# A change to a kernel

A Trainium2 kernel in Tile for eight cores. Each change is traced through the code before it is run; then its result is given, and at the end why.

## The inputs

From the reference program:

~~~python
kernel_name = 'mk_adj_preln_d4_adj_r2_a4d994'
~~~

The reference program's inputs, by name, type and shape, before any split over the cores:

~~~text
x: bfloat16 [16, 512, 128]
adj: bfloat16 [512, 512]
L0_gnn_alpha_train: bfloat16 [512]
L0_gnn_w: bfloat16 [128, 128]
L0_gnn_d: bfloat16 [128]
L0_gnn_fc_in_w: bfloat16 [128, 128]
L0_gnn_fc_in_b: bfloat16 [128]
L1_gnn_W: bfloat16 [128, 128]
L1_gnn_b_lin: bfloat16 [128]
L1_gnn_b: bfloat16 [128]
L2_gnn_W1: bfloat16 [256, 128]
L2_gnn_b1: bfloat16 [256]
L2_gnn_g1: bfloat16 [256]
L2_gnn_be1: bfloat16 [256]
L2_gnn_W2: bfloat16 [128, 256]
L2_gnn_b2: bfloat16 [128]
L2_gnn_g2: bfloat16 [128]
L2_gnn_be2: bfloat16 [128]
L3_gnn_Wg0: bfloat16 [128, 128]
L3_gnn_bg0: bfloat16 [128]
L3_gnn_Wg1: bfloat16 [128, 128]
L3_gnn_bg1: bfloat16 [128]
L3_gnn_Wih: bfloat16 [4, 512, 128]
L3_gnn_Whh: bfloat16 [4, 512, 128]
L3_gnn_bih: bfloat16 [4, 512]
L3_gnn_bhh: bfloat16 [4, 512]
~~~

## The kernel

This version passes the check below.

~~~python
from contextlib import ExitStack
from math import comb
import concourse.bass as bass
from concourse import mybir
from concourse.masks import make_identity
from concourse.kernels.custom_comms.mesh import tile_mesh_allgather_device
BF = mybir.dt.bfloat16
F32 = mybir.dt.float32
AF = mybir.ActivationFunctionType
OP = mybir.AluOpType
P = 128
GROUPS = [list(range(8))]
DT = 0.125
C0 = 0.8125
def input_shard_spec():
    return {"x": (("core_a", "core_b", "hbm"), None, None)}
class _View:
    def __init__(self, buf, path=()):
        self.buf, self.path = buf, path
    def __getitem__(self, key):
        return _View(self.buf, self.path + (("__getitem__", (key,), {}),))
    def __getattr__(self, name):
        if name.startswith("_"):
            raise AttributeError(name)
        return lambda *a, **k: _View(self.buf, self.path + ((name, a, k),))
    def on(self, ap):
        for name, a, k in self.path:
            ap = getattr(ap, name)(*a, **k)
        return ap
class _Buf:
    def __init__(self, tag, slots, index):
        self.tag, self.slots, self.index = tag, slots, index
        self.ops, self.left, self.slot, self.end = [], 0, None, 0.0
    def view(self):
        return _View(self)
class _Slot:
    def __init__(self, ap):
        self.ap, self.buf, self.free, self.acc, self.psum = ap, None, 0.0, {}, "PSUM" in str(ap.space)
class _Op:
    __slots__ = ("eng", "fn", "args", "kw", "dur", "lat", "deps", "succ", "bufs", "prio", "wait", "start", "end", "idx", "bytes", "alts", "at", "cols")
class _Eng:
    def __init__(self, prog, key, real):
        self._p, self._k, self._r = prog, key, real
    def __getattr__(self, name):
        def call(*a, **k):
            return self._p.add(self._k, getattr(self._r, name), name, a, k)
        return call
class Program:
    LAT = {"V": 132.0, "A": 142.0, "T": 198.0, "G": 135.0, "S": 0.0}
    COLD = 5000.0
    FREE = {"V": 1200.0, "A": 1400.0, "G": 200.0, "T": 0.0, "S": 0.0}
    def __init__(self, nc):
        self.nc, self.ops, self.hist, self.tags = nc, [], {}, {}
        self.V, self.A, self.G = _Eng(self, "V", nc.vector), _Eng(self, "A", nc.scalar), _Eng(self, "G", nc.gpsimd)
        self.T, self.S = _Eng(self, "T", nc.tensor), _Eng(self, "S", nc.sync)
    def rot(self, tag, slots):
        lst = self.tags.setdefault(tag, [])
        b = _Buf(tag, slots, len(lst))
        lst.append(b)
        return b.view()
    @staticmethod
    def _is_ap(x):
        return isinstance(x, _View) or (hasattr(x, "tensor") and hasattr(x, "offset"))
    def _region(self, x):
        if isinstance(x, _View):
            key, ap = id(x.buf), x.on(x.buf.slots[0].ap)
        else:
            key, ap = None, x
        dims = [(int(s), int(n)) for s, n in ap.ap]
        if key is None:
            key = ap.tensor.name
        n = 1
        for _, c in dims[1:]:
            n *= c
        off = ap.offset
        if not isinstance(off, int):
            mask = -1
        else:
            off = off % dims[0][0] if dims[0][0] else off
            mask = 1
            for s, c in reversed(dims[1:]):
                if s == 0 or c == 1:
                    continue
                m, have = mask, 1
                while have < c:
                    step = min(have, c - have)
                    m |= m << (s * step)
                    have += step
                mask = m
            mask <<= off
        return key, mask, n, str(ap.dtype), "PSUM" in str(ap.space)
    def add(self, eng, fn, name, a, k, dur=None, lat=None, reads=None, writes=None, after=()):
        k = dict(k)
        after = tuple(after) + tuple(k.pop("after", ()))
        if writes is None:
            outs = [v for kk, v in k.items() if kk in ("out", "accum_out") and v is not None]
            ins = [v for kk, v in k.items() if kk not in ("out", "accum_out") and self._is_ap(v)]
            rest = [v for v in a if self._is_ap(v)]
            if "out" not in k:
                outs.append(rest.pop(0))
            ins += rest
        else:
            outs, ins = writes, reads
        op = _Op()
        op.eng, op.fn, op.args, op.kw, op.idx = eng, fn, a, k, len(self.ops)
        op.deps, op.succ, op.bufs = {}, [], []
        op.bytes, op.cols = 0, 0
        dram = [x for x in outs + ins if not isinstance(x, _View) and "DRAM" in str(x.space)]
        for x in dram:
            op.bytes = 2
            for _, c in x.ap:
                op.bytes *= int(c)
        outs, ins = ([x for x in q if not any(x is y for y in dram)] for q in (outs, ins))
        ro, ri = [self._region(x) for x in outs], [self._region(x) for x in ins]
        marks = [(r[0], -1 if r[4] else r[1], False) for r in ri] + [(r[0], r[1], True) for r in ro]
        op.dur = dur if dur is not None else self._cost(eng, name, k, ro, ri, op)
        op.lat = lat if lat is not None else self.LAT[eng]
        op.alts, op.start = {eng: (fn, op.dur)}, 0.0
        for o in after:
            self._dep(op, o)
        for x in list(outs) + list(ins):
            if isinstance(x, _View) and x.buf not in op.bufs:
                op.bufs.append(x.buf)
                if eng == "T" and x is outs[0]:
                    last = next((o for o in reversed(x.buf.ops) if o.eng == "T"), None)
                    if last is not None:
                        self._dep(op, last)
                x.buf.ops.append(op)
        for key, m, wr in marks:
            keep = []
            for o, om, ow in self.hist.setdefault(key, []):
                if (wr or ow) and (m & om) and o is not op:
                    self._dep(op, o)
                    if wr and om >= 0 and m >= 0 and not (om & ~m):
                        continue
                keep.append((o, om, ow))
            keep.append((op, m, wr))
            self.hist[key] = keep
        self.ops.append(op)
        return op
    def flex(self, outs, ins, alts):
        e0 = min(alts, key=lambda e: alts[e][1])
        op = self.add(e0, alts[e0][0], "flex", tuple(outs) + tuple(ins), {}, dur=alts[e0][1], reads=list(ins), writes=list(outs))
        op.alts = dict(alts)
        return op
    @staticmethod
    def _dep(op, o):
        if o not in op.deps:
            op.deps[o] = True
            o.succ.append(op)
    def _cost(self, eng, name, k, ro, ri, op):
        n = max([r[2] for r in ro[:1] + ri] or [1])
        b16 = all("16" in r[3] for r in ro[:1] + ri)
        psum = any(r[4] for r in ro[:1] + ri)
        ptr = sum(1 for kk in ("scale", "bias", "scalar", "scalar1", "scalar2") if self._is_ap(k.get(kk)))
        if eng == "A":
            table = 42 if len(op.args) > 2 and any(q in str(op.args[2]) for q in ("Exp", "Ln", "Sig", "Tanh")) else 0
            return 51 + table + n / 1.2 + 93 * ptr + (93 if k.get("accum_out") is not None else 0)
        if eng == "T":
            n = op.cols = ro[0][2]
            f32 = any("32" in r[3] for r in ri)
            return max(28.0, n / 1.85) * (4 if f32 else 1)
        if eng == "S":
            return 60.0
        if eng == "G":
            if name == "memset":
                return 30 + n * 0.85
            return 172 + 2.5 * n if "scalar" in name else 102 + 2.18 * n
        if name == "bn_aggr":
            return 81.0
        if name in ("tensor_copy", "tensor_scalar", "tensor_scalar_mul", "tensor_scalar_max", "tensor_scalar_add"):
            nn = ro[0][2]
            rate = (2 if b16 else 1) if psum else (4 if b16 else 2)
            ptr = max(ptr, 0)
            return 69 + nn / 0.96 / rate + 60 * ptr
        if name.startswith("tensor_") and name != "tensor_tensor_reduce":
            return 69 + n / 0.96 / (2 if b16 and not psum else 1)
        if name == "memset":
            return 20 + n * 0.5
        if name == "bn_stats":
            return 69 + n / 0.96
        return 75 + n / 0.96 + 60 * ptr
    def _pass(self, key, slack, back=False):
        ops = self.ops
        pred = (lambda o: o.succ) if back else (lambda o: o.deps)
        succ = (lambda o: o.deps) if back else (lambda o: o.succ)
        nxt = {t: 0 for t in self.tags}
        for lst in self.tags.values():
            for b in lst:
                b.left, b.slot, b.end = len(b.ops), None, 0.0
                for s in b.slots:
                    s.buf, s.free, s.acc = None, 0.0, {}
        free = dict(self.FREE) if not back else {e: 0.0 for e in "VAGTS"}
        dma_free = 0.0
        ready = {e: [] for e in "VAGTS"}
        for op in ops:
            op.wait, op.at = len(pred(op)), {}
            if not op.wait:
                op.at = {e: 0.0 for e in op.alts}
                for e in op.alts:
                    ready[e].append(op)
        def buf_time(op, e):
            t, seen = 0.0, {}
            if back:
                return t
            for b in op.bufs:
                if b.slot is None:
                    i = nxt[b.tag] + seen.get(b.tag, 0)
                    if b.index != i:
                        return None
                    seen[b.tag] = seen.get(b.tag, 0) + 1
                    cand = [s.free for s in b.slots if s.buf is None]
                    if not cand:
                        return None
                    t = max(t, min(cand))
                elif b.slot.psum:
                    for f, x in b.slot.acc.items():
                        if f != e:
                            t = max(t, x)
            return t
        left = len(ops)
        while left:
            best = None
            for e in "VAGTS":
                cands = []
                for op in ready[e]:
                    bt = buf_time(op, e)
                    if bt is None:
                        continue
                    t = max(free[e], op.at[e], bt)
                    if len(op.alts) > 1:
                        fin = t + op.alts[e][1]
                        if any(max(free[f], op.at[f], bt) + op.alts[f][1] < fin - 1 for f in op.alts if f != e):
                            continue
                    cands.append((t, op))
                if not cands:
                    continue
                t0 = min(c[0] for c in cands)
                t, op = min((c for c in cands if c[0] <= t0 + slack), key=lambda c: (key[c[1].idx], c[1].idx))
                if best is None or t < best[0]:
                    best = (t, op, e)
            if best is None:
                raise RuntimeError("no order: " + repr([(o.idx, e, [(b.tag, b.index, nxt[b.tag]) for b in o.bufs if b.slot is None])
                                                        for e in ready for o in ready[e]][:12]))
            t, op, e = best
            for f in op.alts:
                ready[f].remove(op)
            if not back:
                op.eng = e
                op.fn, op.dur = op.alts[e]
                if len(op.alts) > 1:
                    op.lat = self.LAT[e]
                for b in op.bufs:
                    if b.slot is None:
                        b.slot = min((s for s in b.slots if s.buf is None), key=lambda s: s.free)
                        b.slot.buf, b.slot.acc = b, {}
                        nxt[b.tag] += 1
            dur = op.alts[e][1]
            if e == "T" and t < self.COLD and not back:
                dur *= 1.6
            op.start, op.end = t, t + dur
            free[e] = op.end
            if e == "S":
                if back:
                    op.end += 2000 + max(50.0, op.bytes / 330.0)
                else:
                    dma_free = max(dma_free, op.end + 1000) + max(50.0, op.bytes / 330.0)
                    op.end = dma_free + 950
            left -= 1
            if not back:
                for b in op.bufs:
                    b.left -= 1
                    b.end = max(b.end, op.end + self.LAT[e])
                    b.slot.acc[e] = op.end + self.LAT[e]
                    if not b.left:
                        b.slot.buf, b.slot.free = None, b.end
            for s in succ(op):
                for f in s.alts:
                    lat = s.lat if back else op.lat
                    if f == e and e in "TG":
                        lat = 0.0
                    s.at[f] = max(s.at.get(f, 0.0), op.end + lat)
                s.wait -= 1
                if not s.wait:
                    for f in s.alts:
                        ready[f].append(s)
        return max(o.end for o in ops)
    def order(self, slack=60.0, rounds=6):
        ops = self.ops
        best, key = None, {o.idx: float(o.idx) for o in ops}
        for _ in range(rounds):
            span = self._pass(key, slack)
            got = [(o.start, o.idx, o.eng, [(b, b.slot) for b in o.bufs]) for o in ops]
            if best is None or span < best[0]:
                best = (span, got)
            back = {o.idx: -o.end for o in ops}
            full = self._pass(back, slack, back=True)
            key = {o.idx: full - o.end for o in ops}
        self.makespan = best[0]
        for start, idx, eng, bufs in best[1]:
            op = ops[idx]
            op.start, op.eng = start, eng
            op.fn = op.alts[eng][0]
            for b, s in bufs:
                b.slot = s
        return sorted(ops, key=lambda o: (o.start, o.idx))
    def emit(self, order, filler=None, cols=128):
        have, last = 0.0, 1700.0
        def real(x):
            return x.on(x.buf.slot.ap) if isinstance(x, _View) else x
        for op in order:
            if op.eng == "T" and filler is not None:
                gap = op.start - last
                n = int(min((op.start * 1.3 - have) / cols, (gap - 40) / (cols / (1.9 if op.start > self.COLD else 1.2))))
                for _ in range(max(n, 0)):
                    filler()
                    have += cols
                have = max(have, op.start * 1.3 - 1200) + op.cols
                last = op.start + op.dur
            op.fn(*[real(x) for x in op.args], **{kk: real(v) for kk, v in op.kw.items()})
def kernel(tc, ins, outs):
    with ExitStack() as es, tc.manual_schedule():
        prog = Program(tc.nc)
        filler = _body(es, tc, prog, {k: v[:] for k, v in ins.items()}, outs[0][:])
        order = prog.order()
        prog.emit(order, filler)
def _body(es, tc, prog, ins, out):
    nc = tc.nc
    V, A, G, T, S = prog.V, prog.A, prog.G, prog.T, prog.S
    cst = es.enter_context(tc.sbuf_pool(name="cst", bufs=1))
    psp = es.enter_context(tc.psum_pool(name="ps", bufs=1))
    def ct(shape, dt=BF, name=None):
        return cst.tile(shape, dt, name=name)
    slots = {}
    def rt(name, shape, dt=F32, bufs=3):
        if name not in slots:
            slots[name] = [_Slot(ct(shape, dt, "%s_%d" % (name, i))[:]) for i in range(bufs)]
        return prog.rot(name, slots[name])
    shared = {}
    def big(key, name, shape, dt=BF):
        if key not in shared:
            shared[key] = [_Slot(ct([P, 1024], F32, "big_" + key)[:])]
        v = prog.rot("big_" + key, shared[key])
        n = shape[1:]
        if dt == BF:
            v = v.bitcast(BF)
        names = "abcd"[:len(n)]
        if len(n) > 1:
            v = v.rearrange("p (%s) -> p %s" % (" ".join(names), " ".join(names)), **dict(zip(names, n)))
        return v
    ba = [_Slot(psp.tile([P, 512], F32, name="ba%d" % i)[:]) for i in range(3)]
    bs = [_Slot(psp.tile([P, 512], F32, name="bs%d" % i)[:]) for i in range(2)]
    bt = [_Slot(psp.tile([P, 512], F32, name="bt%d" % i)[:]) for i in range(2)]
    warm = psp.tile([P, 512], F32, name="warm")
    fill = ct([P, P], BF, "fill")
    V.memset(fill[:], 0.0)
    banks = {"a": ba, "s": bs, "w": bs, "tp": bt, "gA": ba, "gB": bs + bt[1:], "ptr": bt[:1]}
    def bank(tag):
        v = prog.rot(tag, banks[tag])
        return v.bitcast(BF)[:, 0:512] if tag in ("tp", "ptr") else v
    def tV(n, rate=1, ptr=0):
        return 69 + n / 0.96 / rate + 60 * ptr
    def tA(n, ptr=0):
        return 51 + n / 1.2 + 93 * ptr
    def evac(dst, src, n, rate=1):
        return prog.flex([dst], [src], {
            "V": (lambda d, s: nc.vector.tensor_copy(out=d, in_=s), tV(n, rate)),
            "A": (lambda d, s: nc.scalar.copy(d, s), tA(n))})
    def evac_relu(dst, src, n, rate=1):
        return prog.flex([dst], [src], {
            "V": (lambda d, s: nc.vector.tensor_scalar_max(d, s, 0.0), tV(n, rate)),
            "A": (lambda d, s: nc.scalar.activation(d, s, AF.Relu), tA(n))})
    def affine(dst, src, r, nb, n, relu, rate=2):
        def on_v(d, s, r_, b_):
            nc.vector.tensor_scalar(out=d, in0=s, scalar1=r_, scalar2=b_, op0=OP.mult, op1=OP.add)
            if relu:
                nc.vector.tensor_scalar_max(d, d, 0.0)
        prog.flex([dst], [src, r, nb], {
            "V": (on_v, tV(n, rate, 2) + (tV(n, 4) + 70 if relu else 0)),
            "A": (lambda d, s, r_, b_: nc.scalar.activation(d, s, AF.Relu if relu else AF.Identity, bias=b_, scale=r_), tA(n, 2))})
    nc.scalar.preload_act_table_set("natural_log_exp_and_others")
    pid = nc.vector.partition_id()
    def load(name, shape, src):
        t = ct(shape, BF, name)
        S.dma_start(out=t[:], in_=src)
        return t
    x0 = ct([P, 2, 4, P], BF, "x0")
    xv = ins["x"].rearrange("b (p j) d -> p b j d", j=4)
    adj = ct([P, 4, 512], BF, "adj")
    av = ins["adj"].rearrange("(p j) m -> p j m", j=4)
    S.dma_start(out=x0[:, 0], in_=xv[:, 0])
    alpha = load("alpha", [P, 4], ins["L0_gnn_alpha_train"].rearrange("(p j) -> p j", j=4))
    w0 = load("w0", [P, P], ins["L0_gnn_w"])
    S.dma_start(out=x0[:, 1], in_=xv[:, 1])
    dcol = load("dcol", [P, 1], ins["L0_gnn_d"].rearrange("(k p) -> p k", p=P))
    for h in range(2):
        S.dma_start(out=adj[:, 2 * h:2 * h + 2], in_=av[:, 2 * h:2 * h + 2])
    fcw = load("fcw", [P, P], ins["L0_gnn_fc_in_w"])
    fcb = load("fcb", [P, 1], ins["L0_gnn_fc_in_b"].rearrange("(k p) -> p k", p=P))
    ident = ct([P, P], BF, "ident")
    identf = ct([P, P], F32, "identf")
    for t in (ident, identf):
        prog.add("G", lambda ap: make_identity(nc, ap), "ident", (t[:],), {}, dur=600.0, reads=[], writes=[t[:]])
    idc = ct([P, P], F32, "idc")
    G.tensor_scalar_mul(idc[:], identf[:], C0)
    idd = ct([P, P], BF, "idd")
    G.tensor_scalar_mul(idd[:], identf[:], DT)
    eps = ct([P, 1], F32, "eps")
    V.memset(eps[:], 1e-5)
    zero3 = ct([P, 4], BF, "zero3")
    V.memset(zero3[:], 0.0)
    f0 = ct([P, 4, 260], BF, "f0")
    V.memset(f0[:, :, 256:257], 1.0)
    def const(shape, name, val=0.0, dt=BF):
        t = ct(shape, dt, name)
        G.memset(t[:], val)
        return t
    brw = const([P, P], "brw")
    g9 = const([P, P], "g9")
    t1a = const([P, 2, 3], "t1a", 1.0, F32)
    t2a = const([P, 1, 3], "t2a", 1.0, F32)
    bg0 = const([P, P], "bg0")
    bg1 = const([P, P], "bg1")
    ones = const([P, 512], "ones", 1.0)
    s9T = const([P, 512], "s9T")
    rrow = const([P, 512], "rrow")
    bl = const([P, 4, 4, P], "bl")
    def row(r):
        return r.rearrange("(o p) -> o p", o=1)
    def col(name, n=1):
        return load("c_" + name, [P, n], ins[name].rearrange("(k p) -> p k", p=P))
    w1l = load("w1l", [P, P], ins["L1_gnn_W"])
    blin = col("L1_gnn_b_lin")
    S.dma_start(out=brw[0:1, :], in_=row(ins["L1_gnn_b"]))
    S.dma_start(out=brw[1:2, :], in_=row(ins["L1_gnn_b_lin"]))
    W1n = load("W1n", [P, 2, P], ins["L2_gnn_W1"].rearrange("(h p) d -> p h d", p=P))
    W2n = load("W2n", [P, 256], ins["L2_gnn_W2"])
    g1 = col("L2_gnn_g1", 2)
    be1 = col("L2_gnn_be1", 2)
    g2 = col("L2_gnn_g2")
    be2 = col("L2_gnn_be2")
    wg0 = load("wg0", [P, P], ins["L3_gnn_Wg0"])
    wg1 = load("wg1", [P, P], ins["L3_gnn_Wg1"])
    S.dma_start(out=bg0[0:1, :], in_=row(ins["L3_gnn_bg0"]))
    S.dma_start(out=bg1[0:1, :], in_=row(ins["L3_gnn_bg1"]))
    wihn = load("wihn", [P, 4, 4, P], ins["L3_gnn_Wih"].rearrange("p (g r) d -> r p g d", r=P))
    whhn = load("whhn", [P, 4, 4, P], ins["L3_gnn_Whh"].rearrange("p (g r) d -> r p g d", r=P))
    S.dma_start(out=bl[0:1], in_=ins["L3_gnn_bih"].rearrange("(o p) (g r) -> o p g r", o=1, r=P))
    S.dma_start(out=bl[1:2], in_=ins["L3_gnn_bhh"].rearrange("(o p) (g r) -> o p g r", o=1, r=P))
    def gather(dst, src, pattern, dur):
        prog.add("G", lambda d, s: tile_mesh_allgather_device(tc, d, s, pattern, replica_groups=GROUPS), "gather",
                 (dst, src), {}, dur=dur, lat=150.0, reads=[src], writes=[dst])
    def ln_stats(srcs, nm, post=None):
        n = len(srcs)
        st = rt("lnst" + nm, [P, n, 6], bufs=4)
        mv = rt("lnmv" + nm, [P, n, 2], bufs=4)
        lv, r, nb = (rt("ln" + q + nm, [P, n], bufs=4) for q in "lrn")
        for j in range(n):
            V.bn_stats(out=st[:, j], in_=srcs[j])
        for j in range(n):
            V.bn_aggr(out=mv[:, j], in_=st[:, j])
        A.activation(lv[:], mv[:, :, 1], AF.Ln, bias=eps[:, 0:1])
        A.activation(r[:], lv[:], AF.Exp, scale=-0.5)
        if post is not None:
            r2 = rt("lnq" + nm, [P, n], bufs=4)
            V.tensor_mul(r2[:], r[:], post)
            r = r2
        V.scalar_tensor_tensor(out=nb[:], in0=mv[:, :, 0], scalar=-1.0, in1=r[:], op0=OP.mult, op1=OP.mult)
        return r, nb
    def ln_apply(dst, src, st, j, relu=True, rate=2):
        r, nb = st
        affine(dst, src, r[:, j:j + 1], nb[:, j:j + 1], P, relu, rate)
    adjk = adj[:].rearrange("p j (q k) -> p j k q", k=4)
    a_t = ct([P, 4], F32, "a_t")
    c_t = ct([P, 4], F32, "c_t")
    ea = ct([P, 4], F32, "ea")
    A.activation(ea[:], alpha[:], AF.Exp, scale=-1.0)
    V.tensor_scalar(out=ea[:], in0=ea[:], scalar1=2.0 / DT, scalar2=2.0 / DT, op0=OP.mult, op1=OP.add)
    V.reciprocal(a_t[:], ea[:])
    V.tensor_scalar(out=c_t[:], in0=a_t[:], scalar1=-1.0, scalar2=1.0 - DT - C0, op0=OP.mult, op1=OP.add)
    pt = bank("tp")
    T.transpose(pt[:, 0:P], w0[:], ident[:])
    wT = ct([P, P], BF, "wT")
    evac(wT[:], pt[:, 0:P], P, 2)
    dcl = ct([P, 1], F32, "dcl")
    V.tensor_scalar(out=dcl[:], in0=dcol[:], scalar1=0.0, scalar2=1.0, op0=OP.max, op1=OP.min)
    wTd = ct([P, P], BF, "wTd")
    V.tensor_scalar_mul(wTd[:], wT[:], dcl[:, 0:1])
    pw = bank("w")
    T.matmul(pw[:, 0:P], lhsT=wT[:], rhs=wTd[:], start=True, stop=True)
    PW = big("c", "PW", [P, 8, P], F32)
    V.scalar_tensor_tensor(out=PW[:, 0], in0=pw[:, 0:P], scalar=DT, in1=idc[:], op0=OP.mult, op1=OP.add)
    Mn = big("m", "Mn", [P, 4, 512])
    MT = big("t", "MT", [P, 4, 512])
    Mnk = Mn[:].rearrange("p j (q k) -> p j k q", k=4)
    for j in range(4):
        prog.flex([Mn[:, j]], [adj[:, j], a_t[:, j:j + 1]], {
            "V": (lambda d, s, a: nc.vector.tensor_scalar_mul(d, s, a), tV(512, 4, 1)),
            "A": (lambda d, s, a: nc.scalar.activation(d, s, AF.Copy, scale=a), tA(512, 1)),
            "G": (lambda d, s, a: nc.gpsimd.tensor_scalar_mul(d, s, a), 1530.0)})
        V.scalar_tensor_tensor(out=Mnk[:, j, j], in0=ident[:], scalar=c_t[:, j:j + 1], in1=Mnk[:, j, j],
                               op0=OP.mult, op1=OP.add)
    st0 = [ln_stats([x0[:, b, j] for j in range(4)], "A") for b in range(2)]
    for j in range(4):
        for b in range(2):
            ln_apply(f0[:, j, b * P:(b + 1) * P], x0[:, b, j], st0[b], j, rate=4)
    def mat_T(dst, src_k, j):
        pt = bank("tp")
        for k in range(4):
            T.transpose(pt[:, k * P:(k + 1) * P], src_k(k), ident[:])
        evac(dst[:, :, j * P:(j + 1) * P], pt[:].rearrange("p (k q) -> p k q", k=4), 512, 2)
    for j in range(4):
        mat_T(MT, lambda k, j=j: Mnk[:, j, k], j)
    z1 = ct([P, 4, 260], BF, "z1")
    def z1_tile(t):
        pz = bank("a")
        for k in range(4):
            T.matmul(pz[:, 0:257], lhsT=MT[:, k, t * P:(t + 1) * P], rhs=f0[:, k, 0:257], start=(k == 0), stop=(k == 3))
        evac(z1[:, t, 0:257], pz[:, 0:257], 257)
    b1s, b2s, b3s = (ct([P, 4, 64], BF, "b%ds" % i) for i in (1, 2, 3))
    V.tensor_copy(b1s[:], MT[:, :, bass.ds(pid * 64, 64)])
    z1_tile(0)
    for src, dst in ((b1s, b2s), (b2s, b3s)):
        pb = bank("s")
        for kk in range(4):
            for j in range(4):
                T.matmul(pb[:, kk * 64:(kk + 1) * 64], lhsT=Mnk[:, j, kk], rhs=src[:, j], start=(j == 0), stop=(j == 3))
        evac(dst[:], pb[:, 0:256].rearrange("p (k s) -> p k s", k=4), 256)
    M3 = ct([P, 4, 512], BF, "M3")
    gather(M3[:].rearrange("p k (r s) -> p k r s", r=8), b3s[:], "R p k s -> S p k R s", 2600.0)
    for t in range(1, 4):
        z1_tile(t)
    def trans(dst, srcs):
        pt = bank("tp")
        for j in range(4):
            T.transpose(pt[:, j * P:(j + 1) * P], srcs(j), ident[:])
        evac(dst, pt[:], 512, 2)
    f0T, z1T, z2T = (ct([P, 2, 512], BF, n) for n in ("f0T", "z1T", "z2T"))
    for b in range(2):
        trans(f0T[:, b], lambda j, b=b: f0[:, j, b * P:(b + 1) * P])
    for b in range(2):
        trans(z1T[:, b], lambda j, b=b: z1[:, j, b * P:(b + 1) * P])
    def wpow(m, n0, n1):
        pw = bank("w")
        T.matmul(pw[:, 0:(n1 - n0) * P], lhsT=PW[:, m], rhs=PW[:, 0:n1 - n0], start=True, stop=True)
        evac(PW[:, n0:n1], pw[:, 0:(n1 - n0) * P], (n1 - n0) * P)
    wpow(0, 1, 2)
    wpow(1, 2, 4)
    ImW = ct([P, P], BF, "ImW")
    V.tensor_tensor(out=ImW[:], in0=identf[:], in1=PW[:, 0], op=OP.subtract)
    Gm = ct([P, 9, P], BF, "Gm")
    pt = bank("tp")
    T.transpose(pt[:, 0:P], fcw[:], ident[:])
    evac(Gm[:, 8], pt[:, 0:P], P, 2)
    PWb = ct([P, 8, P], BF, "PWb")
    FP = big("d", "FP", [P, 8, P], F32)
    def fp_half(h):
        for m in range(4 * h, 4 * h + 4):
            c = float(comb(8, m + 1))
            prog.flex([PWb[:, m]], [PW[:, m]], {
                "V": (lambda d, s, c=c: nc.vector.tensor_scalar_mul(d, s, c), tV(P, 2)),
                "G": (lambda d, s, c=c: nc.gpsimd.tensor_scalar_mul(d, s, c), 492.0)})
        pw = bank("w")
        T.matmul(pw[:], lhsT=fcw[:], rhs=PWb[:, 4 * h:4 * h + 4], start=True, stop=True)
        evac(FP[:, 4 * h:4 * h + 4], pw[:].rearrange("p (m d) -> p m d", m=4), 512)
    fp_half(0)
    Qs = {7: idd}
    def q_step(j):
        if j < 8:
            pw = bank("s")
            T.matmul(pw[:, 0:P], lhsT=ImW[:], rhs=Qs[j][:], start=True, stop=True)
            Qs[j - 1] = ct([P, P], BF, "Q%d" % j)
            V.scalar_tensor_tensor(out=Qs[j - 1][:], in0=PW[:, 7 - j], scalar=DT * comb(8, j), in1=pw[:, 0:P],
                                   op0=OP.mult, op1=OP.add)
        prog.flex([Gm[:, j - 1]], [FP[:, 8 - j], Qs[j - 1][:]], {
            "V": (lambda d, a, q: nc.vector.tensor_add(d, a, q), tV(P)),
            "G": (lambda d, a, q: nc.gpsimd.tensor_tensor(out=d, in0=a, in1=q, op=OP.add), 385.0)})
    for j in (8, 7, 6, 5):
        q_step(j)
    wpow(3, 4, 8)
    for b in range(2):
        pz = bank("a")
        for k in range(4):
            T.matmul(pz[:], lhsT=z1[:, k, b * P:(b + 1) * P], rhs=MT[:, k], start=(k == 0), stop=(k == 3))
        evac(z2T[:, b], pz[:], 512)
    fp_half(1)
    for j in (4, 3, 2, 1):
        q_step(j)
    s9 = ct([P, 4, 9], BF, "s9")
    psm = bank("s")
    for t in range(4):
        for k in range(4):
            T.matmul(psm[:, t:t + 1], lhsT=MT[:, k, t * P:(t + 1) * P], rhs=z1[:, k, 256:257], start=(k == 0), stop=(k == 3))
    V.tensor_copy(s9[:, :, 0:1], f0[:, :, 256:257])
    V.tensor_copy(s9[:, :, 1:2], z1[:, :, 256:257])
    V.tensor_copy(s9[:, :, 2:3], psm[:, 0:4].rearrange("p (t o) -> p t o", o=1))
    pw = bank("s")
    for j in range(9):
        T.matmul(pw[:, j:j + 1], lhsT=(ident[:] if j == 8 else PWb[:, 7 - j]), rhs=fcb[:], start=True, stop=True)
    g9T = ct([P, 9], BF, "g9T")
    V.tensor_copy(g9T[:], pw[:, 0:9])
    pt = bank("tp")
    T.transpose(pt[0:9, 0:P], g9T[:], ident[:])
    V.tensor_copy(g9[0:9, :], pt[0:9, 0:P])
    zT = [f0T, z1T, z2T]
    x1 = ct([P, 2, 4, P], F32, "x1")
    def y_own(pu, i, t, stop):
        for rr in range(3):
            for b in range(2):
                T.matmul(pu[:, b * P:(b + 1) * P], lhsT=zT[rr][:, b, t * P:(t + 1) * P], rhs=Gm[:, 3 * i + rr],
                         start=(b == 0 and rr == 0), stop=(stop and b == 1 and rr == 2))
    def y_m3(pu, y, t, nn, stop):
        for k in range(4):
            T.matmul(pu[:, 0:nn], lhsT=M3[:, k, t * P:(t + 1) * P], rhs=y[:, k, 0:nn], start=False,
                     stop=(stop and k == 3))
    y2, y1 = (ct([P, 4, 260], BF, n) for n in ("y2", "y1"))
    V.tensor_copy(y2[:, :, 256:259], s9[:, :, 0:3])
    for t in range(4):
        pu = bank("a")
        y_own(pu, 2, t, True)
        evac(y2[:, t, 0:256], pu[:, 0:256], 256)
    for t in range(4):
        pu = bank("a")
        y_own(pu, 1, t, False)
        T.matmul(pu[:, 256:259], lhsT=ident[:], rhs=zero3[:, 0:3], start=False, stop=False)
        y_m3(pu, y2, t, 259, True)
        evac(y1[:, t, 0:259], pu[:, 0:259], 259)
    V.tensor_copy(s9[:, :, 3:6], y1[:, :, 256:259])
    psm = bank("s")
    for t in range(4):
        for k in range(4):
            T.matmul(psm[:, 4 * t:4 * t + 3], lhsT=M3[:, k, t * P:(t + 1) * P], rhs=y1[:, k, 256:259],
                     start=(k == 0), stop=(k == 3))
    V.tensor_copy(s9[:, :, 6:9], psm[:, 0:16].rearrange("p (t s) -> p t s", s=4)[:, :, 0:3])
    pt = bank("tp")
    for t in range(4):
        T.transpose(pt[0:9, t * P:(t + 1) * P], s9[:, t], ident[:])
    V.tensor_copy(s9T[0:9, :], pt[0:9, :])
    f1 = ct([P, 2, 4, P], BF, "f1")
    f1T, h1T = (ct([P, 2, 512], BF, n) for n in ("f1T", "h1T"))
    h1n = ct([P, 2, 4, P], BF, "h1n")
    ph = {}
    for t in range(4):
        pu = bank("a")
        pv = pu[:, 0:256].rearrange("p (b d) -> p b d", b=2)
        y_own(pu, 0, t, False)
        T.matmul(pv, lhsT=ident[:], rhs=x0[:, :, t], start=False, stop=False)
        y_m3(pu, y1, t, 256, False)
        T.matmul(pv, lhsT=s9T[:, t * P:(t + 1) * P], rhs=g9[:].unsqueeze(1).to_broadcast([P, 2, P]), start=False, stop=True)
        st = ln_stats([pv[:, b] for b in range(2)], "B")
        for b in range(2):
            ln_apply(f1[:, b, t], pv[:, b], st, b, relu=False, rate=1)
        evac(x1[:, :, t], pv, 256)
        pt = bank("tp")
        for b in range(2):
            T.transpose(pt[:, b * P:(b + 1) * P], f1[:, b, t], ident[:])
        evac_relu(f1T[:, :, t * P:(t + 1) * P], pt[:, 0:256].rearrange("p (b q) -> p b q", b=2), 256, 2)
        for b in range(2):
            if t == 0:
                ph[b] = bank("s")
            T.matmul(ph[b][:, t * P:(t + 1) * P], lhsT=w1l[:], rhs=f1T[:, b, t * P:(t + 1) * P], start=True, stop=True)
    for b in range(2):
        prog.flex([h1T[:, b]], [ph[b][:], blin[:, 0:1]], {
            "V": (lambda d, s, a: nc.vector.tensor_scalar_add(d, s, a), tV(512, 1, 1)),
            "A": (lambda d, s, a: nc.scalar.activation(d, s, AF.Identity, bias=a), tA(512, 1))})
    adjs = ct([P, 4, 512], F32, "adjs")
    for t in range(4):
        G.tensor_scalar_mul(adjs[:, t].rearrange("p (k q) -> p k q", k=4), adjk[:, t], -1e-16)
    adjT = ct([P, 4, 512], BF, "adjT")
    for j in range(4):
        mat_T(adjT, lambda k, j=j: adjk[:, j, k], j)
    pb = bank("w")
    T.matmul(pb[:, 0:P], lhsT=ones[:, 0:P], rhs=brw[:], start=True, stop=True)
    bbc = ct([P, P], F32, "bbc")
    evac(bbc[:], pb[:, 0:P], P)
    for b in range(2):
        pn = bank("s")
        for k in range(4):
            T.matmul(pn[:, k * P:(k + 1) * P], lhsT=f1T[:, b, k * P:(k + 1) * P], rhs=w1l[:], start=True, stop=True)
        evac(h1n[:, b], pn[:].rearrange("p (k d) -> p k d", k=4), 512)
        G.tensor_tensor(out=x1[:, b], in0=x1[:, b], in1=bbc[:].unsqueeze(1).to_broadcast([P, 4, P]), op=OP.add)
    deg = ct([P, 4], F32, "deg")
    dinv = ct([P, 4], F32, "dinv")
    dinvB = ct([P, 512], F32, "dinvB")
    Dd = ct([P, 4, P], BF, "Dd")
    dg = ct([P, 4], F32, "dg")
    jk = ct([P, P], BF, "jk")
    pd = bank("w")
    for k in range(4):
        for j in range(4):
            T.matmul(pd[:, k:k + 1], lhsT=adjk[:, j, k], rhs=ones[:, 0:1], start=(j == 0), stop=False)
        for j in range(4):
            T.matmul(pd[:, k:k + 1], lhsT=adjT[:, j, k * P:(k + 1) * P], rhs=ones[:, 0:1], start=False, stop=(j == 3))
    for j in range(4):
        V.tensor_tensor_reduce(out=jk[:], in0=adjk[:, j, j], in1=ident[:], scale=1.0, scalar=0.0,
                               op0=OP.mult, op1=OP.add, accum_out=dg[:, j:j + 1])
    V.tensor_tensor(out=deg[:], in0=pd[:, 0:4], in1=dg[:], op=OP.subtract)
    lv = ct([P, 4], F32, "dlv")
    A.activation(lv[:], deg[:], AF.Ln, bias=1.0)
    A.activation(dinv[:], lv[:], AF.Exp, scale=-0.5)
    for j in range(4):
        prog.flex([Dd[:, j]], [ident[:], dinv[:, j:j + 1]], {
            "V": (lambda d, s, a: nc.vector.tensor_scalar_mul(d, s, a), tV(P, 4, 1)),
            "G": (lambda d, s, a: nc.gpsimd.tensor_scalar_mul(d, s, a), 574.0)})
    pr = bank("w")
    T.matmul(pr[:], lhsT=ones[:, 0:P], rhs=Dd[:].rearrange("p j q -> p (j q)"), start=True, stop=True)
    evac(dinvB[:], pr[:], 512)
    pr = bank("w")
    for k in range(4):
        T.matmul(pr[0:1, :], lhsT=ones[:, 0:1], rhs=adjT[:, k], start=(k == 0), stop=(k == 3))
    evac(rrow[0:1, :], pr[0:1, :], 512)
    def tr_w(dst, blocks):
        pt = bank("tp")
        n = len(blocks)
        for i, bk in enumerate(blocks):
            T.transpose(pt[:, i * P:(i + 1) * P], bk, ident[:])
        evac(dst, pt[:, 0:n * P].rearrange("p (i r) -> p i r", r=P), n * P, 2)
    W1T = ct([P, 2, P], BF, "W1T")
    W2T = ct([P, 2, P], BF, "W2T")
    tr_w(W1T[:], [W1n[:, 0], W1n[:, 1]])
    tr_w(W2T[:], [W2n[:, 0:P], W2n[:, P:2 * P]])
    x2 = ct([P, 2, 4, P], F32, "x2")
    f2 = ct([P, 2, 4, P], BF, "f2")
    rs, ri, mx = (ct([P, 8], F32, n) for n in ("rs", "ri", "mx"))
    aT = ct([P, 2, 512], BF, "aT")
    st1 = ct([P, 2, 2, 6], F32, "st1")
    pz = {}
    for i in range(8):
        b, t = divmod(i, 4)
        p_ = bank("a")
        T.matmul(p_[:], lhsT=h1T[:, b, t * P:(t + 1) * P], rhs=h1T[:, b], start=True, stop=True)
        tt, ng = rt("tt", [P, 512], F32, 4), rt("ng", [P, 512], F32, 4)
        V.tensor_tensor(out=tt[:], in0=p_[:], in1=adjs[:, t], op=OP.mult)
        prog.flex([ng[:]], [tt[:]], {
            "V": (lambda d, s: nc.vector.tensor_scalar(out=d, in0=s, scalar1=0.0, scalar2=None, op0=OP.is_equal), tV(512, 2)),
            "G": (lambda d, s: nc.gpsimd.tensor_scalar(out=d, in0=s, scalar1=0.0, scalar2=None, op0=OP.is_equal), 1452.0)})
        sc, ex = rt("sc", [P, 512], F32, 3), rt("ex", [P, 512], BF, 3)
        V.tensor_tensor_reduce(out=sc[:], in0=tt[:], in1=ng[:], scale=1e16, scalar=3.0e38,
                               op0=OP.add, op1=OP.min, accum_out=mx[:, i:i + 1])
        A.activation(ex[:], sc[:], AF.Exp, bias=mx[:, i:i + 1], scale=-1.0, accum_out=rs[:, i:i + 1])
        pt, PT = bank("tp"), rt("PT", [P, 512], BF, 3)
        for k in range(4):
            T.transpose(pt[:, k * P:(k + 1) * P], ex[:, k * P:(k + 1) * P], ident[:])
        evac(PT[:], pt[:], 512, 2)
        V.reciprocal(ri[:, i:i + 1], rs[:, i:i + 1])
        po = bank("s")
        for k in range(4):
            T.matmul(po[:, 0:P], lhsT=PT[:, k * P:(k + 1) * P], rhs=h1n[:, b, k], start=(k == 0), stop=(k == 3))
        V.scalar_tensor_tensor(out=x2[:, b, t], in0=po[:, 0:P], scalar=ri[:, i:i + 1], in1=x1[:, b, t],
                               op0=OP.mult, op1=OP.add)
        if t % 2:
            st = ln_stats([x2[:, b, t - 1], x2[:, b, t]], "C", dinv[:, t - 1:t + 1])
            for q in range(2):
                ln_apply(f2[:, b, t - 1 + q], x2[:, b, t - 1 + q], st, q)
        if t == 3:
            pa = bank("s")
            for k in range(4):
                T.matmul(pa[:], lhsT=f2[:, b, k], rhs=adjT[:, k], start=(k == 0), stop=False)
                T.matmul(pa[:, k * P:(k + 1) * P], lhsT=f2[:, b, k], rhs=ident[:], start=False, stop=(k == 3))
            V.tensor_tensor(out=aT[:, b], in0=pa[:], in1=dinvB[:], op=OP.mult)
    for b in range(2):
        for h in range(2):
            pz[h, b] = bank("s" if (h, b) == (1, 1) else "a")
            T.matmul(pz[h, b][:], lhsT=W1T[:, h], rhs=aT[:, b], start=True, stop=True)
            V.bn_stats(out=st1[:, h, b], in_=pz[h, b][:])
    def bn_exchange(st, tup, nh, gam, bet, name):
        for h in range(nh):
            V.bn_aggr(out=tup[:, h, 1:3], in_=st[:, h].rearrange("p a s -> p (a s)"))
        ev = ct([P, 8, nh, 3], F32, name + "_ev")
        gather(ev[:].rearrange("p r h s -> p r (h s)"), tup[:].rearrange("p h s -> p (h s)"), "R p f -> S p R f", 900.0)
        mv = ct([P, nh, 2], F32, name + "mv")
        for h in range(nh):
            V.bn_aggr(out=mv[:, h], in_=ev[:, :, h])
        lv, rstd, sc, nm, bi = (ct([P, nh], F32, name + q) for q in ("lv", "rstd", "sc", "nm", "bi"))
        A.activation(lv[:], mv[:, :, 1], AF.Ln, bias=eps[:, 0:1])
        A.activation(rstd[:], lv[:], AF.Exp, scale=-0.5)
        V.tensor_scalar_mul(nm[:], mv[:, :, 0], -1.0)
        V.tensor_mul(nm[:], nm[:], gam[:])
        V.tensor_mul(sc[:], rstd[:], gam[:])
        V.tensor_mul(nm[:], nm[:], rstd[:])
        V.tensor_add(bi[:], bet[:], nm[:])
        return sc, bi
    sc, bi = bn_exchange(st1, t1a, 2, g1, be1, "bn1")
    GT = [1, 0, 2, 3]
    wihT = big("d", "wihT", [P, 4, 4, P])
    whhT = big("m", "whhT", [P, 4, 4, P])
    for p in range(4):
        tr_w(wihT[:, p], [wihn[:, p, GT[gi]] for gi in range(4)])
        tr_w(whhT[:, p], [whhn[:, p, GT[gi]] for gi in range(4)])
    hb = ct([P, 2, 2, 512], BF, "hb")
    st2 = ct([P, 1, 2, 6], F32, "st2")
    pq = {}
    for b in range(2):
        for h in range(2):
            affine(hb[:, h, b], pz[h, b][:], sc[:, h:h + 1], bi[:, h:h + 1], 512, True, 1)
        pq[b] = bank("s")
        for h in range(2):
            T.matmul(pq[b][:], lhsT=W2T[:, h], rhs=hb[:, h, b], start=(h == 0), stop=(h == 1))
        V.bn_stats(out=st2[:, 0, b], in_=pq[b][:])
    sc, bi = bn_exchange(st2, t2a, 1, g2, be2, "bn2")
    x3 = big("c", "x3", [P, 2, 4, P], F32)
    f3 = ct([P, 2, 4, P], BF, "f3")
    o2 = ct([P, 2, 512], BF, "o2")
    st3 = []
    for b in range(2):
        affine(o2[:, b], pq[b][:], sc[:, 0:1], bi[:, 0:1], 512, False, 1)
        pt = bank("tp")
        for j in range(4):
            T.transpose(pt[:, j * P:(j + 1) * P], o2[:, b, j * P:(j + 1) * P], ident[:])
        V.tensor_add(x3[:, b], x2[:, b], pt[:].rearrange("p (j d) -> p j d", j=4))
        st3.append(ln_stats([x3[:, b, j] for j in range(4)], "D"))
        for j in range(4):
            ln_apply(f3[:, b, j], x3[:, b, j], st3[b], j)
    dummy = ct([P, 1], F32, "dummy")
    sig = prog.add("A", lambda d, s, c: nc.scalar.activation(d, s, AF.Sigmoid, bias=c), "sig",
                   (dummy[:], st3[0][0][:, 0:1], st3[1][0][:, 0:1]), {}, dur=1400.0,
                   reads=[st3[0][0][:, 0:1], st3[1][0][:, 0:1]], writes=[dummy[:]])
    hT = ct([P, 2, 512], BF, "hT")
    for b in range(2):
        pa = bank("s")
        for k in range(4):
            T.matmul(pa[:], lhsT=f3[:, b, k], rhs=adjT[:, k], start=(k == 0), stop=(k == 3))
        ag, r0, v1 = rt("ag", [P, 512], BF, 2), rt("r0", [P, 512], BF, 2), rt("v1", [P, 4, P], BF, 2)
        e = evac(ag[:], pa[:], 512)
        pr = bank("a")
        T.matmul(pr[:], lhsT=bg0[:], rhs=rrow[:], start=True, stop=False, after=[e])
        T.matmul(pr[:], lhsT=wg0[:], rhs=ag[:], start=False, stop=True)
        e = evac_relu(r0[:], pr[:], 512)
        pv = bank("s")
        for k in range(4):
            T.matmul(pv[:, k * P:(k + 1) * P], lhsT=r0[:, k * P:(k + 1) * P], rhs=wg1[:], start=True, stop=True)
        evac(v1[:], pv[:].rearrange("p (k d) -> p k d", k=4), 512)
        pg = bank("a")
        T.matmul(pg[:], lhsT=bg1[:], rhs=rrow[:], start=True, stop=False, after=[e])
        for k in range(4):
            T.matmul(pg[:], lhsT=v1[:, k], rhs=adjT[:, k], start=False, stop=(k == 3))
        evac_relu(hT[:, b].rearrange("h (p j) -> h j p", j=4), pg[:].rearrange("h (j p) -> h j p", j=4), 512)
    FG, IG, GG, OG = range(4)
    def xpart(p, t, b):
        nw = 512 // p
        xs = hT[:, b, 0:nw * p].rearrange("h (w s) -> h s w", s=p)[:, t]
        if p == 1:
            d = {IG: bank("gA")[:], GG: bank("gB")[:], OG: bank("gA")[:]}
        else:
            bA, bB = bank("gA"), bank("gB")
            d = {FG: bA[:, 0:nw], IG: bA[:, nw:2 * nw], GG: bB[:, 0:nw], OG: bB[:, nw:2 * nw], "FI": bA[:, 0:2 * nw]}
        for g in ([IG, GG, OG] if t == 0 else [FG, IG, GG, OG]):
            T.matmul(d[g], lhsT=wihT[:, p - 1, g], rhs=xs,
                     start=(p == 1 or g in (FG, GG) or (t == 0 and g == IG)), stop=False)
            T.matmul(d[g], lhsT=bl[:, p - 1, GT[g]], rhs=ones[:, 0:nw], start=False,
                     stop=(t == 0 and (p == 1 or g in (IG, OG))))
        return d
    state = {}
    lslots = slots["tt"] + slots["ng"] + slots["sc"] + [_Slot(ct([P, 256], F32, "l%d" % i)[:]) for i in range(13)]
    def step(p, t, b):
        nw = 512 // p
        d = state.pop(("x", b)) if ("x", b) in state else xpart(p, t, b)
        if t:
            for g in range(4):
                T.matmul(d[g], lhsT=whhT[:, p - 1, g], rhs=state["h", b], start=False, stop=(g in (IG, OG)))
        lt = lambda n, w=1: prog.rot("%s%d" % (n, p), lslots).bitcast(BF)[:, 0:nw * w]
        sfi = lt("sfi", 2 if p > 1 else 1)
        if t:
            A.activation(sfi[:], d["FI"], AF.Sigmoid, after=[sig])
        else:
            A.activation(sfi[:, -nw:], d[IG], AF.Sigmoid, after=[sig])
        tg, so, c = lt("tg"), lt("so"), lt("c")
        A.activation(tg[:], d[GG], AF.Tanh, after=[sig])
        if t:
            u = lt("u")
            V.tensor_tensor(out=u[:], in0=sfi[:, 0:nw], in1=state["c", b], op=OP.mult)
        V.tensor_tensor(out=c[:], in0=sfi[:, -nw:], in1=tg[:], op=OP.mult)
        if t:
            V.tensor_tensor(out=c[:], in0=c[:], in1=u[:], op=OP.add)
        A.activation(so[:], d[OG], AF.Sigmoid, after=[sig])
        state["c", b] = c[:]
        tcn = lt("tc")
        A.activation(tcn[:], c[:], AF.Tanh)
        if t < p - 1:
            state["x", b] = xpart(p, t + 1, b)
        if t == p - 1 and p < 4:
            dst = hT[:, b, 0:nw * p].rearrange("h (w s) -> h s w", s=p)[:, t]
        else:
            dst = lt("hh")[:]
        V.tensor_tensor(out=dst, in0=so[:], in1=tcn[:], op=OP.mult)
        state["h", b] = dst
    ov = out.rearrange("(r b) (p j) d -> p r b j d", r=8, j=4)
    on012 = ct([P, 2, 3, P], BF, "on012")
    on3 = ct([P, 2, P], BF, "on3")
    for p in range(1, 5):
        for t in range(p):
            for b in range(2):
                step(p, t, b)
        if p == 3:
            for b in range(2):
                pt = bank("ptr")
                for j in range(3):
                    T.transpose(pt[:, j * P:(j + 1) * P], hT[:, b].rearrange("h (p j) -> h j p", j=4)[:, j], ident[:])
                V.tensor_add(on012[:, b], x3[:, b, 0:3], pt[:, 0:3 * P].rearrange("p (j d) -> p j d", j=3))
            ev = ct([P, 8, 768], BF, "ev012")
            gather(ev[:], on012[:].rearrange("p b j d -> p (b j d)"), "R p f -> S p R f", 5300.0)
            for b in range(2):
                S.dma_start(out=ov[:, :, b, 0:3], in_=ev[:].rearrange("p r (b j d) -> p r b j d", b=2, j=3)[:, :, b])
        if p == 4:
            for b in range(2):
                pt = bank("ptr")
                T.transpose(pt[:, 0:P], state["h", b], ident[:])
                V.tensor_add(on3[:, b], x3[:, b, 3], pt[:, 0:P])
            ev3 = big("t", "ev3", [P, 8, 256])
            gather(ev3[:], on3[:].rearrange("p b d -> p (b d)"), "R p f -> S p R f", 2400.0)
            for b in range(2):
                S.dma_start(out=ov[:, :, b, 3], in_=ev3[:].rearrange("p r (b d) -> p r b d", b=2)[:, :, b])
    return lambda: nc.tensor.matmul(warm[:, 0:P], lhsT=fill[:], rhs=fill[:], start=True, stop=True)
~~~

## The check

Each version is built for the chip and then run in the instruction-level simulator with its race detector on. The run must end, and the outputs must be finite and agree with the reference within bounds. A version can fail by a data race, a semaphore race, a deadlock, NaN or inf, wrong values, a read of memory that it has not written, or a refusal by the build. The simulator fills memory that was never written with NaN and refuses most reads of bytes that still belong to an earlier tile. Tile gives a tile its slot at its first write; tiles of one tag take their slots in the order in which the code first writes them, while other ready work may be reordered; a deadlock over slots is found when the kernel is built.

## Change 1, to the kernel above

~~~diff
--- before.py
+++ after.py
@@ -3,6 +3,7 @@
 import concourse.bass as bass
 from concourse import mybir
 from concourse.masks import make_identity
+from concourse.libnrt import PhysicalAddress, get_dma_mask_from_physical, logical_to_physical_core_id
 from concourse.kernels.custom_comms.mesh import tile_mesh_allgather_device
 BF = mybir.dt.bfloat16
 F32 = mybir.dt.float32
@@ -447,9 +448,10 @@
     whhn = load("whhn", [P, 4, 4, P], ins["L3_gnn_Whh"].rearrange("p (g r) d -> r p g d", r=P))
     S.dma_start(out=bl[0:1], in_=ins["L3_gnn_bih"].rearrange("(o p) (g r) -> o p g r", o=1, r=P))
     S.dma_start(out=bl[1:2], in_=ins["L3_gnn_bhh"].rearrange("(o p) (g r) -> o p g r", o=1, r=P))
+    last_gather = []
     def gather(dst, src, pattern, dur):
-        prog.add("G", lambda d, s: tile_mesh_allgather_device(tc, d, s, pattern, replica_groups=GROUPS), "gather",
-                 (dst, src), {}, dur=dur, lat=150.0, reads=[src], writes=[dst])
+        last_gather[:] = [prog.add("G", lambda d, s: tile_mesh_allgather_device(tc, d, s, pattern, replica_groups=GROUPS), "gather",
+                 (dst, src), {}, dur=dur, lat=150.0, reads=[src], writes=[dst], after=last_gather)]
     def ln_stats(srcs, nm, post=None):
         n = len(srcs)
         st = rt("lnst" + nm, [P, n, 6], bufs=4)
@@ -887,27 +889,45 @@
     ov = out.rearrange("(r b) (p j) d -> p r b j d", r=8, j=4)
     on012 = ct([P, 2, 3, P], BF, "on012")
     on3 = ct([P, 2, P], BF, "on3")
+    ev, ev3 = ct([P, 2, 8, 3 * P], BF, "ev012"), ct([P, 2, 8, P], BF, "ev3")
+    root = {}
+    G.memset(ev[:].rearrange("p b r f -> p (b r f)").bitcast(F32), 0.0)
+    G.memset(ev3[:].rearrange("p b r f -> p (b r f)").bitcast(F32), 0.0)
+    def enter(a, c):
+        root["cm"] = tc.collective(replica_groups=GROUPS, shared_outs=[a, c], sems=4)
+        root["cc"] = root["cm"].__enter__()
+    prog.add("G", enter, "enter", (ev[:], ev3[:]), {}, dur=300.0, reads=[], writes=[ev[:], ev3[:]], after=last_gather)
+    def to_root(dst, src, k, dur, last=False):
+        def send(d, s):
+            cc = root["cc"]
+            for arm in tc.SwitchCoreId([mybir.EngineType.Pool]):
+                rank, node = arm.logical % 8, arm.node_id_4
+                first = arm.logical - rank
+                phys = [logical_to_physical_core_id(first + r, node) for r in range(8)]
+                pa = PhysicalAddress.from_phys(phys[0], node_id=node)
+                masks = [get_dma_mask_from_physical(f, phys[0]) for f in phys]
+                cc.remote_dma(d[:, rank], s, remote_sem=cc.sems[k], pid=pa.pnc, routing_id=pa.rid, dma_engine_mask=masks[rank])
+                if rank == 0:
+                    cc.wait_inc(cc.sems[k], sum(m.bit_count() for m in masks), acquire=[d])
+            if last:
+                root["cm"].__exit__(None, None, None)
+        prog.add("G", send, "send", (dst, src), {}, dur=dur, lat=150.0, reads=[src], writes=[dst])
     for p in range(1, 5):
         for t in range(p):
             for b in range(2):
                 step(p, t, b)
-        if p == 3:
+        if p >= 3:
             for b in range(2):
                 pt = bank("ptr")
-                for j in range(3):
-                    T.transpose(pt[:, j * P:(j + 1) * P], hT[:, b].rearrange("h (p j) -> h j p", j=4)[:, j], ident[:])
-                V.tensor_add(on012[:, b], x3[:, b, 0:3], pt[:, 0:3 * P].rearrange("p (j d) -> p j d", j=3))
-            ev = ct([P, 8, 768], BF, "ev012")
-            gather(ev[:], on012[:].rearrange("p b j d -> p (b j d)"), "R p f -> S p R f", 5300.0)
-            for b in range(2):
-                S.dma_start(out=ov[:, :, b, 0:3], in_=ev[:].rearrange("p r (b j d) -> p r b j d", b=2, j=3)[:, :, b])
-        if p == 4:
-            for b in range(2):
-                pt = bank("ptr")
-                T.transpose(pt[:, 0:P], state["h", b], ident[:])
-                V.tensor_add(on3[:, b], x3[:, b, 3], pt[:, 0:P])
-            ev3 = big("t", "ev3", [P, 8, 256])
-            gather(ev3[:], on3[:].rearrange("p b d -> p (b d)"), "R p f -> S p R f", 2400.0)
-            for b in range(2):
-                S.dma_start(out=ov[:, :, b, 3], in_=ev3[:].rearrange("p r (b d) -> p r b d", b=2)[:, :, b])
+                if p == 3:
+                    for j in range(3):
+                        T.transpose(pt[:, j * P:(j + 1) * P], hT[:, b].rearrange("h (p j) -> h j p", j=4)[:, j], ident[:])
+                    V.tensor_add(on012[:, b], x3[:, b, 0:3], pt[:, 0:3 * P].rearrange("p (j d) -> p j d", j=3))
+                    to_root(ev[:, b], on012[:, b].rearrange("p j d -> p (j d)"), b, 1500.0)
+                    S.dma_start(out=ov[:, :, b, 0:3], in_=ev[:, b].rearrange("p r (j d) -> p r j d", j=3))
+                else:
+                    T.transpose(pt[:, 0:P], state["h", b], ident[:])
+                    V.tensor_add(on3[:, b], x3[:, b, 3], pt[:, 0:P])
+                    to_root(ev3[:, b], on3[:, b], 2 + b, 1500.0, b == 1)
+                    S.dma_start(out=ov[:, :, b, 3], in_=ev3[:, b])
     return lambda: nc.tensor.matmul(warm[:, 0:P], lhsT=fill[:], rhs=fill[:], start=True, stop=True)
~~~

### Trace

1. The hunks, in order.
   - Imports: `PhysicalAddress`, `get_dma_mask_from_physical` and `logical_to_physical_core_id`.
   - `gather`: each gather now takes `after=last_gather`, a one-element list holding the preceding gather.
   - Output buffers: `ev` becomes [P,2,8,384] bf16. `ev3` becomes its own [P,2,8,128] tile and leaves slot `big_t`. Both are memset to 0 on GpSimd.
   - `enter`: opens `tc.collective` with 4 semaphores and `shared_outs=[ev, ev3]`.
   - `to_root`: a per-core switch on Pool, a `remote_dma` into `d[:, rank]` of `phys[0]`, a wait for rank 0 only, and an exit when `last`.
   - Tail: two gathers become four sends (k = 0..3), each followed by one output DMA per b.

2. Does the gather chain deadlock or refer to itself? `after=last_gather` is evaluated before `last_gather[:] = [...]`, and `add` copies it with `tuple(after)`. Trip 1 (M3) gets an empty tuple, trip 2 (bn1) gets M3 and trip 3 (bn2) gets bn1. `enter` gets bn2. These edges run only from older to newer ops, so there is no cycle, and no gather can be emitted inside the open collective.

3. Space. Old `ev012` was 8*768*2 = 12288 bytes per partition, and new `ev` is 2*8*384*2 = 12288. New `ev3` adds 2*8*128*2 = 4096. The printed tiles come to roughly 184 kB before the change, against about 208 KiB usable, so 4096 more fits with over 20 kB left. Slot `big_t` keeps only `MT`, which is harmless.

4. Are the memsets legal and ordered? `ev` flattens to 6144 bf16, or 3072 F32 words, and `ev3` to 2048 bf16, or 1024 words. GpSimd may write SBUF. `_region` counts elements of the view's own dtype, so the memset mask covers bits 0..3071 while `ev[:]` covers 0..6143. They intersect, so `enter`, listed with `writes=[ev[:], ev3[:]]`, depends on both memsets. Its wider mask then replaces them in `hist`. Every later `send` writes a part of that mask and so follows `enter`, and `root["cc"]` exists by then.

5. Is send k=3, which runs `root["cm"].__exit__`, emitted after the other three? No direct edge joins the four sends, because they write disjoint slices, so emission order rests on start times.
   - For p=4 the tag "ptr" has one slot, `bt[:1]`, and `buf_time` demands index order. The b=1 transpose cannot take the slot until the `tensor_add` into `on3[:, 0]` has finished, plus 132 ns.
   - Another transpose (69 plus 198) and an add then follow. Send 3 therefore becomes ready some hundreds of ns after send 2, beyond `slack=60`.
   - Sends 0 and 1 become ready after p=3, and four recurrence steps per b lie before send 3. At 1500 ns each they are off the Pool well before that.
   - The order is 0, 1, 2, 3 on this model. It is not enforced by an edge, but the gap is large.

6. Shapes. `d[:, rank]` of `ev[:, b]` is [P,384], and its source `on012[:, b]` flattened is [P,384]. For `ev3[:, b]` both sides are [P,128]. For output, `ov[:, :, b, 0:3]` is p r 3 d, and `ev[:, b].rearrange("p r (j d) -> p r j d", j=3)` gives p 8 3 128. The last pair is p 8 128 on both sides. No index leaves its tile.

7. Semaphores on rank 0. Each k has its own `cc.sems[k]`, so increments of different sends cannot mix. The wait is `sum(m.bit_count() for m in masks)` over all eight senders, rank 0's own included. The Trainium skill says each participating DMA engine posts its own increment after its data and that only the full count means landed data. Waiting for the full sum matches that, if `remote_dma` adds one per mask bit. The library body is not printed, so nothing further is claimed.

8. Can the waits lock up? Rank 0 issues its own send and then blocks its Pool queue on the other seven. Nothing those cores need before their k-th send comes from rank 0's later Pool work. The bn gathers precede `enter`. The printed lines show no cycle. How `tc.collective` signals readiness is not printed.

9. Could a remote write meet rank 0's memset? The buffers are named in `shared_outs`, and `enter` follows the memsets on Pool in program order. The skill warns that consecutive Pool instructions are not a barrier between Q7 cores, so safety rests on the collective's entry waiting for the memsets' completion. That code is unseen, and no printed line shows a bypass.

10. Output DMAs on rank 0: `S.dma_start(out=ov[:, :, b, 0:3], in_=ev[:, b]...)` follows `send` through `writes=[dst]`, and `acquire=[d]` ties the reader to the wait. Source lifetimes: `on012` and `on3` halves are written once, so no later write overtakes a remote read.

11. What do the other seven cores write to `out`? In the replaced code every core ran `tile_mesh_allgather_device`, so each held all 16 batches and stored them. In the new code the remote target is always `phys[0]`: `pa = PhysicalAddress.from_phys(phys[0], node_id=node)`. On rank 3, for example, `remote_dma` writes slice 3 of rank 0's `ev`, and nothing writes rank 3's own `ev` after the memset.
    - The output DMAs carry no rank condition, so rank 3 stores 0.0 over all of `out`.
    - Rank 0 alone stores real values, in the order r*2+b.
    - The zeros are finite, so no NaN or unwritten read arises. They differ from the reference, whose values are a residual stream.

12. Does that matter to the check? `input_shard_spec` shards only x, and no output sharding is declared. The earlier kernel gave every core the full result. The statement that outputs must agree with the reference does not limit the comparison to rank 0. If every core's copy is compared, seven of eight are zero; if only the first copy is read, the kernel agrees. The printed text does not decide between them.

13. Weighing. Ordering, shapes, space and per-send semaphores close, apart from unseen library internals. The one certain departure on every schedule is that ranks 1..7 store zeros, which would surface as finite wrong values. The next risk is the hand-held collective around the switch arms, which could be refused or flagged. The forecast leans to wrong values, with a substantial chance of a pass if only the root's output counts.

Verdict before the run: it gives wrong values (chance of passing: 46 in 100).

### Result

The version passed the check.

## Why change 1 passed

A near version read memory that it had not written, or went out of bounds:

~~~text
concourse.bass_interp.WorkerFailure: Worker process crashed during simulation: 2 (exit code 1), 5 (exit code 1)
Worker 2 raised RuntimeError: Attempt to read data for sbuf tensor ev012_348 (id: 221) accessed memory that's uninitialized
(The other workers' errors are in this exception's `raised`, and on stderr.)
~~~

From that version to this one:

~~~diff
--- before.py
+++ after.py
@@ -892,4 +892,6 @@
     ev, ev3 = ct([P, 2, 8, 3 * P], BF, "ev012"), ct([P, 2, 8, P], BF, "ev3")
     root = {}
+    G.memset(ev[:].rearrange("p b r f -> p (b r f)").bitcast(F32), 0.0)
+    G.memset(ev3[:].rearrange("p b r f -> p (b r f)").bitcast(F32), 0.0)
     def enter(a, c):
         root["cm"] = tc.collective(replica_groups=GROUPS, shared_outs=[a, c], sems=4)
~~~

The weakest place is on ranks 1 to 7. Every send targets `phys[0]`, so no remote write fills their `ev` or `ev3`, yet `S.dma_start(out=ov[:, :, b, 0:3], in_=ev[:, b]...)` and its `ev3` twin run on every core.

The two lines `G.memset(ev[:]...bitcast(F32), 0.0)` and `G.memset(ev3[:]...)` write those bytes first. `enter`, with `writes=[ev[:], ev3[:]]`, follows the memsets, each send follows `enter`, and each output DMA follows its send.

The near version differs only by those two memsets. Its workers 2 and 5 crashed; worker 2's message names `ev012_348` as read uninitialized. The output DMA is the only printed local read of `ev`, so it is the reader. The rule comes from the message and the stated check: bytes must be written before they are read.

On rank 0 the eight pushes fill all slices, and `acquire=[d]` makes the later read wait for `sum(m.bit_count() for m in masks)`. Ranks 1 to 7 store zeros, and the run still passed. The inference is that their copies of `out` do not decide the comparison; no printed line says so. A chip run of either version is not run.

The trace in hindsight. Step 13 went wrong. Step 11 correctly found that `pa = PhysicalAddress.from_phys(phys[0], node_id=node)` leaves zeros on ranks 1 to 7. Step 12 then rightly said the text does not decide whose `out` is compared, but step 13 forecast wrong values on that open point. The passing version has those zeros, so they are no fault under this check. The deliberate rooting (`if rank == 0:` alone announcing a count, and the zero fill that has no other use) pointed to a root-only result, though it did not prove one.

Step 8's premise that rank 0 blocks its Pool queue is false: as called here, `cc.wait_inc` holds no engine. It declares a count, and rank 0's later accesses to `d` wait for it. The absence of a cycle stands more easily for that reason.

Step 11's note that "no NaN or unwritten read arises" touched the real protection but was not weighed as the key line. Step 3's 184 kB was stated without an addition; only the 4096-byte growth is shown.

To carry over. When an all-gather becomes a push to one root while every core still stores the landing buffer, check who writes that buffer on the other cores before the store. Establish whose output is compared before counting their filler as wrong values.
